# A change to a kernel

A Trainium2 kernel in raw Bass. Each change is traced through the code before it is run; then its result is given, and at the end why.

## The inputs

From the reference program:

~~~python
kernel_name = 'mk_prb_d2_jaxref_r8_a6f717'
~~~

The reference program's inputs, by name, type and shape:

~~~text
L0_attn_hidden_states: float32 [4, 512, 256]
L0_attn_Wq: float32 [256, 256]
L0_attn_Wk: float32 [256, 256]
L0_attn_Wv: float32 [256, 256]
L0_attn_Wo: float32 [256, 256]
L0_attn_gate: float32 [1, 16, 1, 1]
L0_ffn_gate_w: float32 [8, 256]
L0_ffn_gate_proj: float32 [8, 176, 256]
L0_ffn_up_proj: float32 [8, 176, 256]
L0_ffn_down_proj: float32 [8, 256, 176]
L1_attn_log_decay: float32 [16]
L1_attn_Wq: float32 [256, 256]
L1_attn_Wk: float32 [256, 256]
L1_attn_Wv: float32 [256, 256]
L1_attn_Wo: float32 [256, 256]
L1_attn_Wg1: float32 [256, 16]
L1_attn_Wg2: float32 [16, 256]
L1_attn_norm_w: float32 [256]
L1_ffn_w_router: float32 [256, 8]
L1_ffn_w_gate: float32 [8, 256, 512]
L1_ffn_w_up: float32 [8, 256, 512]
L1_ffn_w_down: float32 [8, 512, 256]
~~~

## The kernel

This version passes the check below. Parts that the changes do not touch are left out, as marked.

~~~python
from contextlib import ExitStack
import concourse.bass as bass
from concourse import mybir
F32 = mybir.dt.float32
F32R = mybir.dt.float32r
BF16 = mybir.dt.bfloat16
U32 = mybir.dt.uint32
I32 = mybir.dt.int32
ALU = mybir.AluOpType
ACT = mybir.ActivationFunctionType
AX_X = mybir.AxisListType.X
P = 128
BATCHES = 4
SEQ = 512
TOK = BATCHES * SEQ
TILES = SEQ // P
D = 256
KT = D // P
HEADS = 16
HD = D // HEADS
HG = 4
GROUPS = HEADS // HG
HH = HEADS // KT
EPS = 1e-5
E = 8
F0 = 176
FT0 = E * F0 // P
# ... lines 28 to 30 left out
BLOCKS = 2 * TOK // P + E - 1
STORES1 = 4
PARTS1 = 3
CH = 128
VW = 32
MW = HH * (HD + 1)
Q_PARTS = (0, 0, 1, 0, 2, 1)
K_PARTS = (0, 1, 0, 2, 0, 1)
STACK = len(Q_PARTS) * HD
STACKM = STACK + 2
def three(nc, out, pairs, last=True, start=True):
# ... lines 42 to 45 left out
        mm = nc.tensor.matmul(out, al, bh, start=False, stop=last and i == n - 1, skip_group_check=True)
# ... lines 47 to 56 left out
    def __init__(self, nc, sb, sem):
        self.nc = nc
        self.stats, self.mv = sb("ln_stats", [P, TILES, 6]), sb("ln_mv", [P, TILES, 2])
        self.vare, self.rstd = sb("ln_vare", [P, TILES]), sb("ln_rstd", [P, TILES])
        self.neghalf, self.held = sb("ln_neghalf", [P, TILES]), sb("ln_held", [P, 1])
        self.neghalf_set, self.stats_done, self.mv_done = sem("ln_neghalf"), sem("ln_stats"), sem("ln_mv")
        self.vare_done, self.rstd_done, self.xn_done = sem("ln_vare"), sem("ln_rstd"), sem("ln_xn")
# ... lines 64 to 70 left out
    def rows(self, xacc, b, t):
        return xacc[:, bass.ds(b * TILES + t, 1), :].rearrange("p a d -> p (a d)")
# ... lines 73 to 89 left out
class Routing:
# ... lines 91 to 99 left out
        self.exp_done, self.step, self.comb_done = sem("rt_exp"), sem("rt_step"), sem("rt_comb")
        self.iota_in = sem("rt_iota_in")
    def load(self, sp, io):
        sp.dma_start(self.iota8[:, :, :], io["iota8"].rearrange("p (t e) -> p t e", e=E)).then_inc(self.iota_in, 16)
# ... lines 104 to 151 left out
    def weigh(self, dve, b, comb):
# ... lines 153 to 160 left out
        for i, w in enumerate((self.w1, self.w2)):
            nc.vector.tensor_tensor(self.eq[i][:, :, :], self.eq[i][:, :, :],
                                    w[:, :].unsqueeze(2).to_broadcast((P, TILES, E)), ALU.mult).then_inc(self.step, 1)
        dve.wait_ge(self.step, self.STEPS * b + 8)
# ... lines 165 to 170 stand in the diff
            return ctx.enter_context(nc.sbuf_tensor("a_" + name, shape, dt))
# ... lines 172 to 178 stand in the diff
        wg = [sb(f"wg{i}", [P, KT, E * F0], F32R) for i in range(2)]
        wu = [sb(f"wu{i}", [P, KT, E * F0], F32R) for i in range(2)]
        wd = [sb(f"wd{i}", [P, FT0, D], F32R) for i in range(2)]
        weights = (wqk, wv, wg, wu, wd)
# ... lines 183 to 194 stand in the diff
        h = [sb(f"h{i}", [P, SEQ]) for i in range(2)]
        hh = [[sb(f"hh{i}{j}", [P, SEQ], F32R) for j in range(2)] for i in range(HSLOTS)]
# ... lines 197 to 203 stand in the diff
        ones, xT_ps, xhi, xlo, xf_hi, xf_lo = (sem(n) for n in ("ones", "xT_ps", "xhi", "xlo", "xf_hi", "xf_lo"))
        logits_ps, combT_ps, cT_copied, qk_ps, v_ps, v_copied, kfT_ps, kf_copied, memory_ps, memory_copied = (
            sem(n) for n in ("logits_ps", "combT_ps", "cT_copied", "qk_ps", "v_ps", "v_copied", "kfT_ps", "kf_copied",
                             "memory_ps", "memory_copied"))
        sined, rotated, min_done, exp_done, features = (sem(n) for n in ("sined", "rotated", "min", "exp", "features"))
        part_done, rest_done = [sem(f"part{i}") for i in range(3)], sem("rest")
        v_stored, qf_stored, parts_stored, cT_stored = (sem(n) for n in ("v_st", "qf_st", "parts_st", "cT_st"))
        cbc_in = [sem(f"cbc_in{i}") for i in range(2)]
        gate_up_ps, silu_done, mult_done, weighted, hi_done, lo_done, down_ps = (
# ... lines 213 to 231 left out
        def loop(eng, run):
            with eng.Fori(0, BATCHES - 1) as b:
                run(b, False)
            run(BATCHES - 1, True)
# ... lines 236 to 251 left out
        def run_steps(eng, tile, steps):
            def run(b, last):
# ... lines 254 to 259 stand in the diff
            def load_weights(n, names):
                lo = 0
                for name in names:
                    dst = raw(n, weights[n])
# ... lines 264 to 306 left out
            with sp.Fori(0, BATCHES - 1) as b:
# ... lines 308 to 313 stand in the diff
                s = j % FT0
                pool.wait_ge(hi_done, FT0 * b + j + 1)
# ... lines 316 to 319 left out
            def rest(i):
                def step(n):
                    half = slice(KT * i, KT * (i + 1))
                    pool.wait_ge(part_done[0], 2 * n + i + 1)
                    pool.wait_ge(features, 2 * n + i + 1)
                    nc.gpsimd.tensor_tensor(qk[:, half, :], qk[:, half, :], parts[0][:, half, :],
                                            ALU.subtract).then_inc(rest_done, 1)
                return step
            def third(i):
                def step(n):
                    half = slice(KT * i, KT * (i + 1))
                    pool.wait_ge(part_done[1], 2 * n + i + 1)
                    pool.wait_ge(parts_stored, 48 * n)
                    nc.gpsimd.tensor_tensor(parts[2][:, half, :], qk[:, half, :], parts[1][:, half, :],
                                            ALU.subtract).then_inc(part_done[2], 1)
# ... lines 335 to 338 left out
            steps = {(0, 0): (power,), (8, 0): (rest(0),), (9, 0): (third(0), rest(1)), (10, 0): (third(1),)}
            def split_lo(n):
                pool.wait_ge(w_split, n + 1)
                nc.gpsimd.tensor_tensor(weights[n][1][:, :, :], raw(n, weights[n]), weights[n][0][:, :, :].bitcast(F32),
                                        ALU.subtract).then_inc(w_done[n], 1)
            at_first = dict(steps)
# ... lines 345 to 351 stand in the diff
                act.wait_ge(raw_in[n % 2], RAW_IN[n])
                nc.scalar.activation(weights[n][0][:, :, :], raw(n, weights[n]), ACT.Copy).then_inc(w_split, 1)
# ... lines 354 to 370 left out
                def step(n):
                    half = slice(KT * i, KT * (i + 1))
                    act.wait_ge(min_done, 2 * n + i + 1)
                    nc.scalar.activation(rot[:, half, :], rot[:, half, :], ACT.Exp).then_inc(exp_done, 1)
                return step
            def first(i):
                def step(n):
                    half = slice(KT * i, KT * (i + 1))
                    act.wait_ge(rotated, 2 * n + i + 1)
                    act.wait_ge(parts_stored, 48 * n)
                    nc.scalar.activation(parts[0][:, half, :], qk[:, half, :], ACT.Copy).then_inc(part_done[0], 1)
                return step
            def second(i):
                def step(n):
                    half = slice(KT * i, KT * (i + 1))
                    act.wait_ge(rest_done, 2 * n + i + 1)
                    nc.scalar.activation(parts[1][:, half, :], qk[:, half, :], ACT.Copy).then_inc(part_done[1], 1)
# ... lines 388 to 414 left out
        def _(dve):
# ... lines 416 to 464 left out
                def step(n):
                    half = slice(KT * i, KT * (i + 1))
                    dve.wait_ge(exp_done, 2 * n + i + 1)
                    nc.vector.scalar_tensor_tensor(rot[:, half, :], qk[:, half, :], 0.0, rot[:, half, :],
                                                   ALU.max, ALU.add).then_inc(features, 1)
# ... lines 470 to 479 left out
            def add(b):
                dve.wait_ge(down_ps, FT0 * b + FT0)
                x = xacc[:, bass.ds(b * TILES, TILES), :]
                nc.vector.tensor_tensor(x, psO[:, :, :], x, ALU.add).then_inc(added, 1)
            steps = {(0, 0): (moments,), (1, 0): (normalise,), (2, 0): (split_xT,), (3, 0): (route,), (4, 0): (route_weights,),
# ... lines 485 to 490 stand in the diff
            at_first[8, 0] = (feature(1),)
# ... lines 492 to 500 stand in the diff
            def tile(b, j):
                s = j % FT0
# ... lines 503 to 577 left out
            steps = {(1, 1): (turn_x,), (2, 1): (logits,), (4, 1): (turn_comb,), (5, 1): (project_qk(0),),
# ... lines 579 to 582 left out
            at_first[8, 0] = (lambda n: pe.wait_ge(ones, 2),)
            at_first[6, 2] = (lambda n: pe.wait_ge(w_done[2], 1), lambda n: pe.wait_ge(w_done[3], 1), lambda n: tile(0, 0))
# ... lines 585 to 593 stand in the diff
PAIRS = 2 * TOK // P
CHUNK_LOADS = 2 * len(Q_PARTS) + 4
NC = SEQ // CH
def load_chunk(sp, scratch, chunk, n, landed):
    b, t = n // NC, slice(n % NC * CH, (n % NC + 1) * CH)
    for op, dst, parts in ((0, chunk["qst"], Q_PARTS), (1, chunk["kst"], K_PARTS)):
        for i, part in enumerate(parts):
# ... lines 601 to 608 left out
def middle(nc, io, scratch, keep):
    with ExitStack() as ctx:
        def sb(name, shape, dt=F32):
            return ctx.enter_context(nc.sbuf_tensor("b_" + name, shape, dt))
        def sem(name):
            return stage_semaphore(nc, keep, "b_" + name)
        def sems(name, n):
            return [sem(f"{name}{i}") for i in range(n)]
# ... lines 617 to 630 stand in the diff
        gates = sb("gates", [P, 2, HEADS])
        after, before = sb("after", [P, P]), sb("before", [P, 1])
        rel, causal = sb("rel", [P, P]), sb("causal", [P, P])
# ... lines 634 to 640 stand in the diff
        wr = [sb(f"wr{i}", [P, KT, RW], F32R) for i in range(2)]
        qf = sb("qf", [P, KT, SEQ])
        scale, both = sb("scale", [P, 2, HEADS]), sb("both", [P, 2, D])
# ... lines 644 to 647 left out
        xT = [sb(f"xT{i}", [P, KT, SEQ], F32R) for i in range(2)]
        half = sb("half", [P, KT, SEQ])
        parts = [sb(f"part{i}", [P, KT, SEQ], BF16) for i in range(3)]
        v32 = sb("v32", [P, TILES, HEADS, VW])
        low, lowT, sg = sb("low", [P, TILES, HD]), sb("lowT", [HD, SEQ]), sb("sg", [P, TILES, D])
        qd, kd = sb("qd", [P, KT, SEQ]), sb("kd", [P, TILES, D])
# ... lines 654 to 661 left out
        inrow = probs[0][:, :, :].rearrange("p h n -> p (h n)").bitcast(BF16).rearrange("p (j n) -> p j n", n=P)
        spare = probs[1][:, :, :].rearrange("p h n -> p (h n)").bitcast(BF16)
        inblk = spare[:, 0:PAIRS * B].rearrange("p (j n) -> p j n", n=B)
        ids = spare[:, PAIRS * B:3 * PAIRS * B].rearrange("p (j n) -> p j n", n=2 * B)
        rows0, rows1 = (vst[g][:, :, :].rearrange("p t n -> p (t n)") for g in range(2))
        chosen = rows0[:, 0:PAIRS * E].rearrange("p (j e) -> p j e", e=E)
        place = rows0[:, PAIRS * E:(PAIRS + T) * E].rearrange("p (t e) -> p t e", e=E)
        above = rows0[:, (PAIRS + T) * E:(PAIRS + 2 * T) * E].rearrange("p (e t) -> p e t", t=T)
        passed = rows1[:, 0:B * E].rearrange("p (n e) -> p n e", e=E)
        psE = [ctx.enter_context(nc.psum_tensor(f"b_psE{i}", [P, SEQ], F32)) for i in range(2)]
        psM = ctx.enter_context(nc.psum_tensor("b_psM", [P, 2, SEQ], F32))
# ... lines 673 to 685 stand in the diff
            sem(n) for n in ("qf_in", "heads_ps", "recips", "scaled", "terms", "combined"))
# ... lines 687 to 691 left out
        part_done = sems("part", 3)
        part_stored, stored = keep["part_stored"], keep["stored"]
        cast, rank_ps, routed, rows_done, invert_ps, put_done, early_in = (
            sem(n) for n in ("cast", "rank_ps", "routed", "rows", "invert_ps", "put", "early_in"))
# ... lines 696 to 710 stand in the diff
                batch(b + 1, b, False)
            batch(BATCHES - 1, BATCHES - 2, True)
            for slot in ALONE:
                for step in steps.get(slot, ()):
                    step(BATCHES - 1)
        ALONE = (*range(9), 10, 9, 11, "rank", 12, 15, 14, 13, "invert")
        def alone(n):
            return isinstance(n, int) and n == BATCHES - 1
        def second(n):
            return psM if alone(n) else psX
# ... lines 721 to 735 stand in the diff
                    sp.wait_ge(max_in[(g - 1) % GROUPS], before)
                sp.dma_start(scratch["max"], nmT[i][:, :]).then_inc(max_out, 16)
# ... lines 738 to 746 stand in the diff
                             (gates[:, 1, :], io["gate_attn"].to_broadcast((P, HEADS)))):
                sp.dma_start(dst, src).then_inc(consts_in, 16)
            routing.load(sp, io)
            for dst, src in ((rqk[:, :, 0:D], "Wq1"), (rqk[:, :, D:2 * D], "Wk1"), (rkv[:, :, 0:D], "Wk1"),
                             (rkv[:, :, D:2 * D], "Wv1"), (rr[:, :, 0:E], "router1"), (rr[:, :, E:RW], "Wg1"),
# ... lines 752 to 760 stand in the diff
                if g == 1:
                    sp.wait_ge(heads_ps, TILES * b)
                    sp.dma_start(qf[:, :, :], scratch["qf"][b].rearrange("k p n -> p k n")).then_inc(qf_in, 16)
                for k in range(TILES - 1):
# ... lines 765 to 771 stand in the diff
                sp.dma_start(scratch["qd"][n].rearrange("k p n -> p k n"), qd[:, :, :]).then_inc(stored, 16)
                for j in range(3):
                    sp.wait_ge(part_done[j], 2 * n + 1)
# ... lines 775 to 794 left out
            def store_last(n):
# ... lines 796 to 800 left out
                else:
                    store_kd(n)
                    store_k(n)
# ... lines 804 to 809 stand in the diff
                        sp.dma_start(dst, io[name].rearrange("(k p) n -> p k n", p=P) if name == "Wo1" else
                                     io[name].to_broadcast((P, D)) if name == "norm_w" else io[name]).then_inc(early_in, 16)
                    for c in range(2):
                        load_chunk(sp, scratch, chunk[c], c, early_in)
# ... lines 814 to 823 left out
        def _(pool):
            def attend(b, g, last, beside):
                for k in range(TILES):
                    beside(k)
            def combine(t):
                def step(n):
                    pool.wait_ge(terms, TILES * n + t + 1)
                    if t == 0:
                        pool.wait_ge(xn_stored, 16 * n)
                    nc.gpsimd.tensor_tensor(combined[:, t, :], both[:, 0, :], both[:, 1, :], ALU.add).then_inc(combined_done, 1)
# ... lines 834 to 843 left out
                def step(n):
                    pool.wait_ge(part_done[0], 2 * n + i + 1)
                    if i == 0:
                        pool.wait_ge(qd_done, n + 1)
                    nc.gpsimd.tensor_tensor(half[:, :, :], half[:, :, :], parts[0][:, :, :], ALU.subtract).then_inc(rest_done, 1)
                return step
            def third(n):
                pool.wait_ge(part_done[1], 2 * n + 1)
                nc.gpsimd.tensor_tensor(parts[2][:, :, :], half[:, :, :], parts[1][:, :, :], ALU.subtract).then_inc(part_done[2], 1)
            def third_key(n):
                if alone(n):
# ... lines 855 to 863 stand in the diff
            nc.gpsimd.memset(v32[:, :, :, HD:VW], 0.0).then_inc(padded, 1)
            for i, (dst, src) in enumerate(((wqk, rqk), (wkv, rkv), (wr, rr))):
                pool.wait_ge(w_hi, i + 1)
# ... lines 867 to 873 left out
        def _(act):
# ... lines 875 to 894 left out
                def step(n):
                    act.wait_ge(half_ps, 2 * n + i + 1)
                    act.wait_ge(part_done[2], 2 * n + i)
                    nc.scalar.activation(half[:, :, :], psX[:, :, :], ACT.Silu).then_inc(half_done, 1)
# ... lines 899 to 933 left out
            def silu_v(n):
# ... lines 935 to 955 stand in the diff
                for h in range(HG):
# ... lines 957 to 971 stand in the diff
                for t in range(TILES):
                    if ahead:
                        reduce(G + 2, g % 2, t)
                    if t == 0 and not (last and g == GROUPS - 1):
                        dve.wait_ge(max_out, 16 * G)
                        dve.wait_ge(nmT_ready, G + 2)
# ... lines 978 to 984 stand in the diff
                nc.vector.tensor_copy(outT[:, g, :], psV[:, :]).then_inc(out_copied, 1)
# ... lines 986 to 1115 left out
            def invert(n):
# ... lines 1117 to 1127 left out
                nc.vector.scalar_tensor_tensor(put[:, :], slot_id[:, :], 1.0, slot_pad[:, :],
                                               ALU.subtract, ALU.add).then_inc(put_done, 1)
# ... lines 1130 to 1154 stand in the diff
                if t == 0 and heads[0] == 0:
                    pe.wait_ge(stack_in[g], LOADED * (b + 1))
                for h in heads:
                    pe.wait_ge(rows_used[h % 2], 8 * n + 2 * t + h // 2)
                    nc.tensor.matmul(psM[:, h % 2, :], qst[g][0:STACK, h, t * P:(t + 1) * P], kst[g][0:STACK, h, :],
                                     start=True, stop=True).then_inc(rows_ready, 1)
            def turn_max(n, i):
                pe.wait_ge(negmax_parts, n + 1)
                pe.wait_ge(nmT_copied, n)
                for t in range(TILES):
                    mm = nc.tensor.transpose(psN[0:2 * HG, t * P:(t + 1) * P],
                                             nmparts[i][:, t, :, :].rearrange("p a h -> p (a h)"), identb[:, :])
                mm.then_inc(nmT_ready, 1)
# ... lines 1168 to 1311 left out
            def invert(n):
                pe.wait_ge(rows_done, 2)
                for j in range(PAIRS):
                    if j % (PAIRS // 4) == 0:
                        pe.wait_ge(rows_done, 3 + j // (PAIRS // 4))
# ... lines 1317 to 1330 stand in the diff
                pe.wait_ge(w_lo, 3)
            loop(pe, attend, {0: (heads(0),), 1: (heads(1),), 2: (heads(2),), 3: (heads(3),), 4: (turn_combined,), 5: (project_out,),
# ... lines 1333 to 1342 left out
    steps = []
# ... lines 1344 to 1352 left out
    first, tail = 7, 3
    order = [("light", *step) for step in steps[:first]]
    rest = steps[first:]
    order += [("turn", 0, 0), ("turn", 1, 0), ("gate", 0, 0), ("up", 0, 0), ("turn", 2, 0)]
    slots, used, given = BLOCKS * 5, 0, 0
# ... lines 1358 to 1367 left out
def layer1_main(nc, io, scratch, keep, out):
    with ExitStack() as ctx:
        def sb(name, shape, dt=F32):
            return ctx.enter_context(nc.sbuf_tensor("d_" + name, shape, dt))
        def ps(name, shape):
            return ctx.enter_context(nc.psum_tensor("d_" + name, shape, F32))
        def sem(name):
            return stage_semaphore(nc, keep, "d_" + name)
        def sems(name, n):
            return [sem(f"{name}{i}") for i in range(n)]
        xacc, hot, wts = keep["xacc"], keep["hot"], keep["wts"]
        decay, cdec = keep["decay"], keep["cdec"]
# ... lines 1380 to 1382 left out
        xT = [sb(f"xT{i}", [P, KT, P]) for i in range(2)]
# ... lines 1384 to 1387 left out
        put, take, expert, chunk = keep["put"], keep["take"], keep["expert"], keep["chunk"]
        qst, kst, v, kd, sg, qd = ([c[n] for c in chunk] for n in ("qst", "kst", "v", "kd", "sg", "qd"))
        ident, sel, blockmask, normw, wo = (keep[n] for n in ("ident", "sel16", "blockmask", "normw", "wo1"))
# ... lines 1391 to 1393 left out
        state, update = sb("state", [P, KT, P]), sb("update", [P, KT, P])
# ... lines 1395 to 1404 left out
        scores_ps, probs_done, probs_used = sems("scores_ps", GROUPS), sems("probs", GROUPS), sem("probs_used")
# ... lines 1406 to 1411 left out
        order = main_order()
# ... lines 1413 to 1703 left out
def two_layers(nc, io, out):
    with ExitStack() as ctx:
        def sb(name, shape, dt=F32):
            return ctx.enter_context(nc.sbuf_tensor(name, shape, dt))
        def dram(name, shape, dt=F32):
            return nc.dram_tensor("scratch_" + name, shape, dt, kind="Internal").ap()
        scratch = {
# ... lines 1711 to 1720 left out
            "xn1": dram("xn1", (BATCHES, SEQ, D)),
            "ys1": dram("ys1", (2 * TOK + BLOCKS * P, D)),
# ... lines 1723 to 1728 stand in the diff
            keep["hot"] = [inner.enter_context(nc.sbuf_tensor(f"hot{i}", [P, TOK // P, E], F32)) for i in range(2)]
            keep["wts"] = [inner.enter_context(nc.sbuf_tensor(f"wts{i}", [P, TOK // P], F32)) for i in range(2)]
            keep["stored"], keep["part_stored"], keep["xn_stored"] = (
# ... lines 1732 to 1748 stand in the diff
def constants():
# ... lines 1750 to 1766 left out
    c['after'] = np.tile((p + 1).astype(np.float32), (128, 1))
# ... lines 1768 to 1795 left out
    io = {}
    for name, a in arrays.items():
        io[name] = nc.dram_tensor(f"in_{name}_dram", a.shape, mybir.dt.from_np(a.dtype), kind="ExternalInput").ap()
# ... lines 1799 to 1802 left out
~~~

## The check

Each version is built for the chip and then run in the instruction-level simulator with its race detector on. The run must end, and the outputs must be finite and agree with the reference within bounds. A version can fail by a data race, a semaphore race, a deadlock, NaN or inf, wrong values, a read of memory that it has not written, or a refusal by the build. The simulator fills memory that was never written with NaN and refuses most reads of bytes that still belong to an earlier tile.

## Change 1, to the kernel above

~~~diff
--- before.py
+++ after.py
@@ -165,6 +165,38 @@
         nc.vector.tensor_tensor(comb, self.eq[0][:, :, :], self.eq[1][:, :, :], ALU.add).then_inc(self.comb_done, 1)
 FAHEAD = 2
 FRONT_TILES = FT0 // 2 + 1
+FIRST = 2
+GROUP_LOADS = 2 * len(Q_PARTS) + 1
+def load_group(sp, scratch, keep, b, g):
+    for op, dst, order in ((0, keep["qst"], Q_PARTS), (1, keep["kst"], K_PARTS)):
+        for i, part in enumerate(order):
+            row = (g % 2) * HG * HD
+            src = scratch["parts"][b, part, KT * op + g // 2, row:row + HG * HD, :]
+            sp.dma_start(dst[g][i * HD:(i + 1) * HD, :, :],
+                         src.rearrange("(h d) t -> d h t", d=HD)).then_inc(keep["first"].stack_in[g], 16)
+    sp.dma_start(keep["vst"][g][:, :, :], scratch["v"][b, :, g * HG * VW:(g + 1) * HG * VW]
+                 .rearrange("(t p) n -> p t n", p=P)).then_inc(keep["first"].stack_in[g], 16)
+class Maxima:
+    def __init__(self, nc, sb):
+        self.nc = nc
+        self.negmax = [sb(f"negmax{i}", [P, TILES, HG]) for i in range(2)]
+        self.nmparts = [sb(f"nmparts{i}", [P, TILES, 2, HG], BF16) for i in range(2)]
+        self.nmT = [sb(f"nmT{i}", [2 * HG, SEQ], BF16) for i in range(2)]
+        self.stack_in, self.max_in = ([nc.alloc_semaphore(f"{n}{g}") for g in range(GROUPS)] for n in ("stack_in", "max_in"))
+        self.max_out, self.rows_ready = nc.alloc_semaphore("max_out"), nc.alloc_semaphore("rows_ready")
+        self.rows_used = [nc.alloc_semaphore(f"rows_used{i}") for i in range(2)]
+        self.negmax_hi, self.negmax_parts = nc.alloc_semaphore("negmax_hi"), nc.alloc_semaphore("negmax_parts")
+        self.nmT_ready, self.nmT_copied = nc.alloc_semaphore("nmT_ready"), nc.alloc_semaphore("nmT_copied")
+    def split_max(self, dve, n, i, reused=True):
+        nc = self.nc
+        if reused:
+            dve.wait_ge(self.nmT_ready, n - 1)
+        for used in self.rows_used:
+            dve.wait_ge(used, 8 * n + 8)
+        nc.vector.tensor_copy(self.nmparts[i][:, :, 0, :], self.negmax[i][:, :, :]).then_inc(self.negmax_hi, 1)
+        dve.wait_ge(self.negmax_hi, n + 1)
+        nc.vector.tensor_tensor(self.nmparts[i][:, :, 1, :], self.negmax[i][:, :, :], self.nmparts[i][:, :, 0, :],
+                                ALU.subtract).then_inc(self.negmax_parts, 1)
 def layer0_front(nc, io, scratch, keep):
     with ExitStack() as ctx:
         def sb(name, shape, dt=F32):
@@ -172,7 +204,7 @@
         def sem(name):
             return stage_semaphore(nc, keep, "a_" + name)
         xacc, mem = keep["xacc"], keep["mem"]
-        ident, cos, sin, = sb("ident", [P, P]), sb("cos", [P, SEQ]), sb("sin", [P, SEQ])
+        ident, cos, sin, = keep["ident"], sb("cos", [P, SEQ]), sb("sin", [P, SEQ])
         headmask = sb("headmask", [P, MW])
         wqk = [sb(f"wqk{i}", [P, KT, 2 * D], F32R) for i in range(2)]
         wv = [sb(f"wv{i}", [P, KT, D + E], F32R) for i in range(2)]
@@ -183,12 +215,11 @@
         norm, routing = Norm(nc, sb, sem), Routing(nc, sb, sem)
         xn = sb("xn", [P, TILES, D])
         kf = xn
-        xT = [sb(f"xT{i}", [P, KT, SEQ], F32R) for i in range(2)]
+        xT, qk, rot, parts, v32 = (keep[n] for n in ("xT", "qk", "rot", "parts", "v32"))
+        parts = [*parts, sb("part2", [P, 2 * KT, SEQ], BF16)]
+        first, identb = keep["first"], keep["identb"]
+        qst, kst, vst = keep["qst"], keep["kst"], keep["vst"]
         xTf = [sb(f"xTf{i}", [P, KT, SEQ], F32R) for i in range(2)]
-        qk = sb("qk", [P, 2 * KT, SEQ])
-        rot = sb("rot", [P, 2 * KT, SEQ])
-        parts = [sb(f"part{i}", [P, 2 * KT, SEQ], BF16) for i in range(3)]
-        v32 = sb("v32", [P, TILES, HEADS, VW])
         comb = sb("comb", [P, TILES, E])
         cT = sb("cT", [E, SEQ])
         cbc = sb("cbc", [P, FT0 * SEQ])
@@ -197,7 +228,7 @@
         psT = ctx.enter_context(nc.psum_tensor("a_psT", [P, 2, SEQ], F32))
         psG = ctx.enter_context(nc.psum_tensor("a_psG", [P, 4, SEQ], F32))
         psO = ctx.enter_context(nc.psum_tensor("a_psO", [P, TILES, D], F32))
-        ident_in = sem("ident_in")
+        ident_in, identb_done, ones_set = sem("ident_in"), sem("identb"), sem("ones_set")
         consts_in, x0_in, x_in, w_split = (sem(n) for n in ("consts_in", "x0_in", "x_in", "w_split"))
         w_done = [sem(f"w_done{n}") for n in range(len(weights))]
         raw_in = [sem(f"raw_in{i}") for i in range(2)]
@@ -254,6 +285,8 @@
                 for t in tiles(b, last, tile, steps):
                     pass
             return run
+        def first_products(t):
+            return range(HG * (t - FIRST), min(HG * (t - FIRST + 1), 2 * 16)) if t >= FIRST else ()
         block = ctx.enter_context(nc.Block())
         @block.sync
         def _(sp):
@@ -308,6 +341,18 @@
                 front(b + 1)
             for done, n in ((v_stored, 1), (qf_stored, 1), (parts_stored, 3), (cT_stored, 1)):
                 sp.wait_ge(done, 16 * n * BATCHES)
+            sp.wait_ge(part_done[2], 2 * BATCHES)
+            sp.wait_ge(kfT_ps, BATCHES)
+            sp.wait_ge(memory_ps, BATCHES)
+            sp.wait_ge(xf_hi, BATCHES)
+            sp.wait_ge(xf_lo, BATCHES)
+            for g in range(GROUPS):
+                load_group(sp, scratch, keep, 0, g)
+            sp.wait_ge(first.nmT_copied, 1)
+            sp.dma_start(scratch["max"], first.nmT[0][:, :]).then_inc(first.max_out, 16)
+            sp.wait_ge(first.max_out, 16)
+            sp.dma_start(qst[0][STACK:STACKM, :, :],
+                         scratch["max"].rearrange("(a h) t -> a h t", a=2)).then_inc(first.max_in[0], 16)
         @block.gpsimd
         def _(pool):
             def tile(b, j):
@@ -345,7 +390,24 @@
             at_first[1, 0] = tuple(lambda b, n=n: split_lo(n) for n in (2, 3))
             at_first[6, 1] = (lambda b: split_lo(4),)
             start(tile, at_first)
-            loop(pool, run_steps(pool, tile, steps))
+            def ones_rows(g):
+                if g == 0:
+                    for done, n in ((qf_stored, 1), (parts_stored, 3)):
+                        pool.wait_ge(done, 16 * n * BATCHES)
+                    pool.wait_ge(kfT_ps, BATCHES)
+                    pool.wait_ge(v_ps, BATCHES)
+                    pool.wait_ge(xf_lo, BATCHES)
+                    pool.wait_ge(features, 2 * BATCHES)
+                    pool.wait_ge(part_done[1], 2 * BATCHES)
+                    pool.wait_ge(part_done[2], 2 * BATCHES)
+                pool.wait_ge(lo_done, FT0 * (BATCHES - 1) + FIRST + g + FAHEAD + 1)
+                nc.gpsimd.memset(kst[g][STACK:STACKM, :, :], 1.0).then_inc(ones_set, 1)
+                pool.wait_ge(ones_set, g + 1)
+            def run(b, last):
+                for t in tiles(b, last, tile, steps):
+                    if last and FIRST <= t < FIRST + GROUPS:
+                        ones_rows(t - FIRST)
+            loop(pool, run)
         @block.scalar
         def _(act):
             def split_hi(n):
@@ -485,6 +547,7 @@
                      (5, 0): (copy_cT,), (6, 0): (rotate(0),), (7, 0): (rotate(1),), (7, 1): (feature(0),), (8, 0): (feature(1), copy_xTf),
                      (10, 0): (memory,)}
             dve.wait_ge(x0_in, 16)
+            dve.wait_ge(ident_in, 16)
             at_first = dict(steps)
             at_first[0, 1] = (lambda n: split_lo(0), lambda n: split_lo(1))
             at_first[2, 1] = (copy_xTf,)
@@ -492,9 +555,23 @@
             at_first[5, 1] = (lambda n: dve.wait_ge(consts_in, 48), lambda n: dve.wait_ge(ones, 2))
             start(tile, at_first)
             dve.wait_ge(x_in, 16 * (BATCHES - 1))
+            def first_maxima(p):
+                n, t, h = p // 16, p // HG % TILES, p % HG
+                dve.wait_ge(first.rows_ready, p + 1)
+                nc.vector.tensor_reduce(first.negmax[n][:, t, h:h + 1], psT[:, h % 2, :], AX_X, ALU.max,
+                                        negate=True).then_inc(first.rows_used[h % 2], 1)
+                if p % 16 == 15:
+                    first.split_max(dve, n, n, False)
+                if p == 19:
+                    dve.wait_ge(first.nmT_ready, 1)
+                    nc.vector.tensor_copy(first.nmT[0][:, :], psT[0:2 * HG, 0, 0:SEQ // 2].bitcast(BF16)).then_inc(first.nmT_copied, 1)
             def run(b, last):
-                run_steps(dve, tile, steps)(b, last)
+                for t in tiles(b, last, tile, steps):
+                    if last:
+                        for p in first_products(t):
+                            first_maxima(p)
                 add(b)
+            nc.vector.tensor_copy(identb[:, :], ident[:, :]).then_inc(identb_done, 1)
             loop(dve, run)
         @block.tensor
         def _(pe):
@@ -585,9 +662,32 @@
             at_first[7, 2] = (lambda n: tile(0, 1),)
             start(None, at_first)
             pe.wait_ge(w_done[4], 1)
+            def first_rows(p):
+                n, t, h = p // 16, p // HG % TILES, p % HG
+                if p == 0:
+                    pe.wait_ge(memory_copied, KT * BATCHES)
+                if p % 16 == 0:
+                    pe.wait_ge(first.stack_in[n], 16 * GROUP_LOADS)
+                if p == 20:
+                    pe.wait_ge(identb_done, 1)
+                    pe.wait_ge(first.negmax_parts, 1)
+                    pe.wait_ge(first.rows_used[0], p // 2)
+                    for i in range(TILES):
+                        mm = nc.tensor.transpose(psT[0:2 * HG, 0, i * P // 2:(i + 1) * P // 2].bitcast(BF16),
+                                                 first.nmparts[0][:, i, :, :].rearrange("p a h -> p (a h)"), identb[:, :])
+                    mm.then_inc(first.nmT_ready, 1)
+                    pe.wait_ge(first.nmT_copied, 1)
+                pe.wait_ge(first.rows_used[h % 2], 2 * (p // HG) + h // 2)
+                nc.tensor.matmul(psT[:, h % 2, :], qst[n][0:STACK, h, t * P:(t + 1) * P], kst[n][0:STACK, h, :],
+                                 start=True, stop=True).then_inc(first.rows_ready, 1)
             def run(b, last):
                 for t in tiles(b, last, tile, steps):
+                    ahead = first_products(t) if last else ()
+                    for p in ahead[:2]:
+                        first_rows(p)
                     down(b, t)
+                    for p in ahead[2:]:
+                        first_rows(p)
             loop(pe, run)
 RW = E + HD
 PSLOTS = 2
@@ -617,14 +717,10 @@
         xacc, mem, hot, wts = keep["xacc"], keep["mem"], keep["hot"], keep["wts"]
         decay, cdec = keep["decay"], keep["cdec"]
         put, take, expert, chunk = keep["put"], keep["take"], keep["expert"], keep["chunk"]
-        ident, identb = keep["ident"], sb("identb", [P, P], BF16)
-        qst = [sb(f"qst{g}", [STACKM, HG, SEQ], BF16) for g in range(GROUPS)]
-        kst = [sb(f"kst{g}", [STACKM, HG, SEQ], BF16) for g in range(GROUPS)]
-        vst = [sb(f"vst{g}", [P, TILES, HG * VW]) for g in range(GROUPS)]
+        ident, identb, first = keep["ident"], keep["identb"], keep["first"]
+        qst, kst, vst = keep["qst"], keep["kst"], keep["vst"]
         probs = [sb(f"probs{k}", [P, HG, SEQ]) for k in range(PSLOTS)]
-        negmax = [sb(f"negmax{i}", [P, TILES, HG]) for i in range(2)]
-        nmparts = [sb(f"nmparts{i}", [P, TILES, 2, HG], BF16) for i in range(2)]
-        nmT = [sb(f"nmT{i}", [2 * HG, SEQ], BF16) for i in range(2)]
+        negmax, nmparts, nmT = first.negmax, first.nmparts, first.nmT
         outT = sb("outT", [P, GROUPS, SEQ])
         norm, routing = Norm(nc, sb, sem), Routing(nc, sb, sem)
         sel = sb("sel", [P, HG * (HD + 1)])
@@ -634,7 +730,7 @@
         ldrows, ldall = sb("ldrows", [P, KT]), sb("ldall", [P, HEADS])
         qdec, kdec = sb("qdec", [P, KT, P]), sb("kdec", [P, HEADS])
         wo, wg2 = sb("wo", [P, KT, D]), sb("wg2", [HD, D])
-        rqk, rkv = outT[:, 0:KT, :], outT[:, KT:2 * KT, :]
+        rqk, rkv = sb("rqk", [P, KT, 2 * D]), sb("rkv", [P, KT, 2 * D])
         rr = sb("rr", [P, KT, RW])
         wqk = [sb(f"wqk{i}", [P, KT, 2 * D], F32R) for i in range(2)]
         wkv = [sb(f"wkv{i}", [P, KT, 2 * D], F32R) for i in range(2)]
@@ -673,13 +769,11 @@
         psV = ctx.enter_context(nc.psum_tensor("b_psV", [P, SEQ], F32))
         psN = ctx.enter_context(nc.psum_tensor("b_psN", [P, SEQ], BF16))
         psX = ctx.enter_context(nc.psum_tensor("b_psX", [P, 2, SEQ], F32))
-        ident_in, ones, identb_done = sem("ident_in"), sem("ones"), sem("identb")
-        stack_in, max_in, max_out = sems("stack_in", GROUPS), sems("max_in", GROUPS), sem("max_out")
+        stack_in, max_in, max_out = first.stack_in, first.max_in, first.max_out
         scores_ready, scores_used = sem("scores_ready"), sems("scores_used", 2)
         probs_used = sem("probs_used")
-        rows_ready, rows_used = sem("rows_ready"), sems("rows_used", 2)
-        negmax_hi, negmax_parts = sem("negmax_hi"), sem("negmax_parts")
-        nmT_ready, nmT_copied, out_copied = sem("nmT_ready"), sem("nmT_copied"), sem("out_copied")
+        rows_ready, rows_used, negmax_parts = first.rows_ready, first.rows_used, first.negmax_parts
+        nmT_ready, nmT_copied, out_copied = first.nmT_ready, first.nmT_copied, sem("out_copied")
         consts_in, weights_in, w_hi, w_lo, tables, masked, g_done, omg_done, padded = (
             sem(n) for n in ("consts_in", "weights_in", "w_hi", "w_lo", "tables", "masked", "g_done", "omg_done", "padded"))
         qf_in, heads_ps, recips, scaled, terms, combined_done = (
@@ -696,15 +790,16 @@
         EARLY = 16 * (len(keep["consts"]) + 2 * CHUNK_LOADS)
         low_ps, low_done, lowT_ps, lowT_done, gate_ps, gate_done, kk_ps, kk_done, v_ps, v_done = (
             sem(n) for n in ("low_ps", "low", "lowT_ps", "lowT", "gate_ps", "gate", "kk_ps", "kk", "v_ps", "v"))
-        LOADED = 16 * (2 * len(Q_PARTS) + 1)
+        LOADED = 16 * GROUP_LOADS
         CONSTS, WEIGHTS = 8 * 16, 8 * 16
         TABLES = HEADS + KT + 2
         STORES, PARTS = 16 * STORES1, 16 * PARTS1
         SLOTS = GROUPS * TILES
-        def loop(eng, attend, steps, ready=lambda: None):
+        def loop(eng, attend, steps, ready=lambda: None, setup={}):
             def batch(b, beside, last):
                 for g in range(GROUPS):
-                    attend(b, g, last, lambda k: [step(beside) for step in steps.get(TILES * g + k, ()) if beside is not None])
+                    attend(b, g, last, lambda k: [step() for step in setup.get(TILES * g + k, ())] if beside is None else
+                           [step(beside) for step in steps.get(TILES * g + k, ())])
             batch(0, None, False)
             ready()
             with eng.Fori(0, BATCHES - 2) as b:
@@ -721,15 +816,6 @@
         block = ctx.enter_context(nc.Block())
         @block.sync
         def _(sp):
-            def load(b, g):
-                for op, dst, order in ((0, qst, Q_PARTS), (1, kst, K_PARTS)):
-                    for i, part in enumerate(order):
-                        row = (g % 2) * HG * HD
-                        src = scratch["parts"][b, part, KT * op + g // 2, row:row + HG * HD, :]
-                        sp.dma_start(dst[g][i * HD:(i + 1) * HD, :, :],
-                                     src.rearrange("(h d) t -> d h t", d=HD)).then_inc(stack_in[g], 16)
-                sp.dma_start(vst[g][:, :, :], scratch["v"][b, :, g * HG * VW:(g + 1) * HG * VW]
-                             .rearrange("(t p) n -> p t n", p=P)).then_inc(stack_in[g], 16)
             def send_max(n, g, i, before=None):
                 sp.wait_ge(nmT_copied, n)
                 if before is not None:
@@ -738,9 +824,6 @@
                 sp.wait_ge(max_out, 16 * n)
                 sp.dma_start(qst[g][STACK:STACKM, :, :],
                              scratch["max"].rearrange("(a h) t -> a h t", a=2)).then_inc(max_in[g], 16)
-            load(0, 0)
-            sp.dma_start(ident[:, :], io["ident"]).then_inc(ident_in, 16)
-            load(0, 1)
             for dst, src in ((sel[:, :], io["sel17"]), (after[:, :], io["after"]), (rel[:, :], io["rel"]), (causal[:, :], io["causal"]),
                              (before[:, :], io["before"]), (ldrows[:, :], io["log_decay_rows"]),
                              (ldall[:, :], io["log_decay"].to_broadcast((P, HEADS))),
@@ -752,9 +835,6 @@
                              (wo[:, :, :], "Wo0")):
                 sp.dma_start(dst, io[src].rearrange("(k p) n -> p k n", p=P)).then_inc(weights_in, 16)
             sp.dma_start(wg2[:, :], io["Wg2"]).then_inc(weights_in, 16)
-            load(0, 2)
-            send_max(1, 0, 0)
-            load(0, 3)
             def attend(b, g, last, beside):
                 if not (last and g == GROUPS - 1):
                     send_max(GROUPS * b + g + 2, (g + 1) % GROUPS, (g + 1) % 2, 16 * b + 16)
@@ -765,7 +845,7 @@
                     beside(k)
                 if not last:
                     sp.wait_ge(probs_used, TILES * (GROUPS * b + g + 1))
-                    load(b + 1, g)
+                    load_group(sp, scratch, keep, b + 1, g)
                 beside(TILES - 1)
             def store_q(n):
                 sp.wait_ge(qd_done, n + 1)
@@ -804,6 +884,7 @@
                     store_v(n)
             def early(n):
                 if alone(n):
+                    sp.wait_ge(probs_used, SLOTS * BATCHES)
                     sp.wait_ge(stored, STORES)
                     sp.wait_ge(part_stored, 2 * PARTS)
                     for dst, name in keep["consts"]:
@@ -855,9 +936,6 @@
                     pool.wait_ge(part_done[1], 2 * n + 2)
                     nc.gpsimd.tensor_tensor(parts[2][:, :, :], half[:, :, :], parts[1][:, :, :],
                                             ALU.subtract).then_inc(part_done[2], 1)
-            for g in range(GROUPS):
-                nc.gpsimd.memset(kst[g][STACK:STACKM, :, :], 1.0).then_inc(ones, 1)
-            pool.wait_ge(ones, GROUPS)
             norm.setup(pool)
             nc.gpsimd.memset(onesb[:, :], 1.0).then_inc(padded, 1)
             nc.gpsimd.memset(ones8[:, :], 1.0).then_inc(padded, 1)
@@ -935,21 +1013,30 @@
                 act.wait_ge(v_ps, n + 1)
                 nc.scalar.activation(v32[:, :, :, 0:HD], second(n)[:, :, :].rearrange("p a (t h d) -> p (a t) h d", t=2, d=HD),
                                      ACT.Silu).then_inc(v_done, 1)
-            act.wait_ge(consts_in, CONSTS)
-            nc.scalar.activation(gates[:, 1, :], gates[:, 1, :], ACT.Sigmoid).then_inc(g_done, 1)
-            for k in range(KT):
-                nc.scalar.activation(qdec[:, k, :], after[:, :], ACT.Exp, scale=ldrows[:, k:k + 1]).then_inc(tables, 1)
-            nc.scalar.activation(kdec[:, :], ldall[:, :], ACT.Exp, scale=before[:, 0:1]).then_inc(tables, 1)
-            nc.scalar.activation(cdec[:, :], ldrows[:, :], ACT.Exp, scale=float(CH)).then_inc(tables, 1)
-            for n in range(HEADS):
-                nc.scalar.activation(decay[:, n, :], rel[:, :], ACT.Exp, scale=ldall[:, n:n + 1]).then_inc(tables, 1)
-            act.wait_ge(weights_in, WEIGHTS)
-            act.wait_ge(padded, 3)
-            for dst, src in ((wqk, rqk), (wkv, rkv), (wr, rr)):
-                nc.scalar.activation(dst[0][:, :, :], src[:, :, :], ACT.Copy).then_inc(w_hi, 1)
+            def tables_small():
+                act.wait_ge(consts_in, CONSTS)
+                nc.scalar.activation(gates[:, 1, :], gates[:, 1, :], ACT.Sigmoid).then_inc(g_done, 1)
+                for k in range(KT):
+                    nc.scalar.activation(qdec[:, k, :], after[:, :], ACT.Exp, scale=ldrows[:, k:k + 1]).then_inc(tables, 1)
+                nc.scalar.activation(kdec[:, :], ldall[:, :], ACT.Exp, scale=before[:, 0:1]).then_inc(tables, 1)
+                nc.scalar.activation(cdec[:, :], ldrows[:, :], ACT.Exp, scale=float(CH)).then_inc(tables, 1)
+            def tables_decay(i):
+                def step():
+                    for n in range(HG * i, HG * (i + 1)):
+                        nc.scalar.activation(decay[:, n, :], rel[:, :], ACT.Exp, scale=ldall[:, n:n + 1]).then_inc(tables, 1)
+                return step
+            def weights_hi(dst, src):
+                def step():
+                    act.wait_ge(weights_in, WEIGHTS)
+                    act.wait_ge(padded, 3)
+                    nc.scalar.activation(dst[0][:, :, :], src[:, :, :], ACT.Copy).then_inc(w_hi, 1)
+                return step
             loop(act, attend, {4: (copy_combT,), 8: (copy_xT,), 9: (silu_half(0),), 10: (first_part_beside,), 11: (first_part_last, second_part, gap_exp),
                                12: (silu_half(1),), 13: (gate,), 14: (first_key, silu_kk),
-                               15: (silu_v,), "invert": (second_key,)})
+                               15: (silu_v,), "invert": (second_key,)},
+                 setup={4: (tables_small,), 5: (tables_decay(0),), 6: (tables_decay(1),), 7: (tables_decay(2),),
+                        8: (tables_decay(3),), 9: (weights_hi(wqk, rqk),), 10: (weights_hi(wkv, rkv),),
+                        11: (weights_hi(wr, rr),)})
         @block.vector
         def _(dve):
             def reduce(n, i, t):
@@ -957,15 +1044,6 @@
                     dve.wait_ge(rows_ready, 16 * n + HG * t + h + 1)
                     nc.vector.tensor_reduce(negmax[i][:, t, h:h + 1], psM[:, h % 2, :], AX_X, ALU.max,
                                             negate=True).then_inc(rows_used[h % 2], 1)
-            def split_max(n, i, reused=True):
-                if reused:
-                    dve.wait_ge(nmT_ready, n - 1)
-                for used in rows_used:
-                    dve.wait_ge(used, 8 * n + 8)
-                nc.vector.tensor_copy(nmparts[i][:, :, 0, :], negmax[i][:, :, :]).then_inc(negmax_hi, 1)
-                dve.wait_ge(negmax_hi, n + 1)
-                nc.vector.tensor_tensor(nmparts[i][:, :, 1, :], negmax[i][:, :, :], nmparts[i][:, :, 0, :],
-                                        ALU.subtract).then_inc(negmax_parts, 1)
             def attend(b, g, last, beside):
                 G = GROUPS * b + g
                 ahead = not (last and g >= GROUPS - 2)
@@ -978,7 +1056,7 @@
                         nc.vector.tensor_copy(nmT[(g + 1) % 2][:, :], psN[0:2 * HG, :]).then_inc(nmT_copied, 1)
                     beside(t)
                     if t == TILES - 1 and ahead:
-                        split_max(G + 2, g % 2)
+                        first.split_max(dve, G + 2, g % 2)
                 dve.wait_ge(probs_used, TILES * (G + 1))
                 if g == 0:
                     dve.wait_ge(heads_ps, TILES * b)
@@ -1130,25 +1208,15 @@
                 dve.wait_ge(put_done, 2)
                 nc.vector.tensor_scalar(take[:, :], put[:, :], TOK - 1, None, ALU.bitwise_and).then_inc(put_done, 1)
                 routing.weigh_pair(dve, n, wts)
-            dve.wait_ge(ident_in, 16)
-            nc.vector.tensor_copy(identb[:, :], ident[:, :]).then_inc(identb_done, 1)
-            for t in range(TILES):
-                reduce(0, 0, t)
-            split_max(0, 0, reused=False)
-            for t in range(TILES):
-                reduce(1, 1, t)
-                if t == 0:
-                    dve.wait_ge(nmT_ready, 1)
-                    nc.vector.tensor_copy(nmT[0][:, :], psN[0:2 * HG, :]).then_inc(nmT_copied, 1)
-            split_max(1, 1, reused=False)
-            dve.wait_ge(g_done, 1)
-            nc.vector.tensor_scalar(gates[:, 0, :], gates[:, 1, :], -1.0, 1.0, ALU.mult, ALU.add).then_inc(omg_done, 1)
-            dve.wait_ge(omg_done, 1)
-            dve.wait_ge(tables, TABLES)
-            dve.wait_ge(w_lo, 3)
+            def ready():
+                dve.wait_ge(g_done, 1)
+                nc.vector.tensor_scalar(gates[:, 0, :], gates[:, 1, :], -1.0, 1.0, ALU.mult, ALU.add).then_inc(omg_done, 1)
+                dve.wait_ge(omg_done, 1)
+                dve.wait_ge(tables, TABLES)
+                dve.wait_ge(w_lo, 3)
             loop(dve, attend, {0: (weigh_terms(0),), 1: (weigh_terms(1),), 2: (weigh_terms(2),), 3: (weigh_terms(3),), 4: (tables_for_ranks,), 5: (residual,), 6: (moments,),
                                7: (normalise,), 8: (split_xT,), 10: (copy_low, add_picks), 11: (copy_lowT,), "rank": (rank,), 12: (route_weights,),
-                               13: (first_part,), 15: (third_part, decay_k_beside), 14: (second_part, decay_k_last), "invert": (invert,)})
+                               13: (first_part,), 15: (third_part, decay_k_beside), 14: (second_part, decay_k_last), "invert": (invert,)}, ready)
         @block.tensor
         def _(pe):
             def rows(n, g, t, b, heads):
@@ -1317,14 +1385,6 @@
                     mm = nc.tensor.matmul(psE[0][:, 0:2 * B], inrow[:, j, :], ids[:, j, :],
                                           start=j == 0, stop=j == PAIRS - 1, skip_group_check=True)
                 mm.then_inc(invert_ps, 1)
-            for t in range(TILES):
-                rows(0, 0, t, 0, range(HG))
-            pe.wait_ge(identb_done, 1)
-            for t in range(TILES):
-                rows(1, 1, t, 0, range(HG))
-                if t == 0:
-                    turn_max(0, 0)
-            pe.wait_ge(ones, GROUPS)
             def ready():
                 pe.wait_ge(consts_in, CONSTS)
                 pe.wait_ge(weights_in, WEIGHTS)
@@ -1723,6 +1783,24 @@
         }
         keep = {"xacc": sb("xacc", [P, TOK // P, D]), "semaphores": []}
         with ExitStack() as inner:
+            def early(name, shape, dt=F32):
+                return inner.enter_context(nc.sbuf_tensor(name, shape, dt))
+            keep["qk"], keep["rot"] = early("qk", [P, 2 * KT, SEQ]), early("rot", [P, 2 * KT, SEQ])
+            keep["parts"] = [early(f"part{i}", [P, 2 * KT, SEQ], BF16) for i in range(2)]
+            keep["xT"] = [early(f"xT{i}", [P, KT, SEQ], F32R) for i in range(2)]
+            keep["v32"] = early("v32", [P, TILES, HEADS, VW])
+            keep["ident"], keep["identb"] = early("ident", [P, P]), early("identb", [P, P], BF16)
+            keep["first"] = Maxima(nc, early)
+            def words(t):
+                return t[:, :, :].rearrange("p a n -> p (a n)")
+            half = HG * SEQ // 2
+            stacks = [words(keep[n])[:, i * half:(i + 1) * half].bitcast(BF16) for n in ("qk", "rot") for i in range(2)]
+            stacks += [words(t) for t in keep["parts"]]
+            stacks += [words(t).bitcast(BF16) for t in keep["xT"]]
+            keep["qst"], keep["kst"] = ([t.rearrange("p (h n) -> p h n", h=HG) for t in stacks[i::2]] for i in range(2))
+            values = keep["v32"][:, :, :, :].rearrange("p t h w -> p (t h w)")
+            quarter = TILES * HG * VW
+            keep["vst"] = [values[:, g * quarter:(g + 1) * quarter].rearrange("p (t n) -> p t n", t=TILES) for g in range(GROUPS)]
             keep["mem"] = inner.enter_context(nc.sbuf_tensor("mem", [P, BATCHES * KT, MW], F32))
             layer0_front(nc, io, scratch, keep)
             end_stage(nc, keep)
@@ -1732,17 +1810,19 @@
                 nc.alloc_semaphore(n) for n in ("stored", "part_stored", "xn_stored"))
             keep["decay"] = inner.enter_context(nc.sbuf_tensor("decay", [P, HEADS, CH], F32))
             keep["cdec"] = inner.enter_context(nc.sbuf_tensor("cdec", [P, KT], F32))
-            def early(name, shape, dt=F32):
-                return inner.enter_context(nc.sbuf_tensor(name, shape, dt))
             keep["put"], keep["take"], keep["expert"] = (early(n, [P, BLOCKS + 1], dt) for n, dt in
                                                          (("put", U32), ("take", U32), ("expert", I32)))
-            keep["ident"], keep["sel16"], keep["blockmask"] = early("ident", [P, P]), early("sel16", [P, HG * HD]), early("blockmask", [P, P])
+            keep["sel16"], keep["blockmask"] = early("sel16", [P, HG * HD]), early("blockmask", [P, P])
             keep["normw"], keep["wo1"] = early("normw", [P, D]), early("wo1", [P, KT, D])
             keep["consts"] = ((keep["sel16"][:, :], "sel16"), (keep["blockmask"][:, :], "blockmask"),
                               (keep["normw"][:, :], "norm_w"), (keep["wo1"][:, :, :], "Wo1"))
-            keep["chunk"] = [{n: early(f"chunk_{n}{i}", shape, dt) for n, shape, dt in
-                              (("qst", [STACK, HEADS, CH], BF16), ("kst", [STACK, HEADS, CH], BF16), ("v", [P, HEADS, VW], F32),
-                               ("kd", [P, D], F32), ("sg", [P, D], F32), ("qd", [P, D], F32))} for i in range(2)]
+            rows = stacks[4].bitcast(F32)
+            keep["chunk"] = [{"qst": stacks[2 * i][0:STACK, :].rearrange("p (h n) -> p h n", h=HEADS),
+                              "kst": stacks[2 * i + 1][0:STACK, :].rearrange("p (h n) -> p h n", h=HEADS),
+                              "v": values[:, 2 * i * SEQ:(2 * i + 1) * SEQ].rearrange("p (h w) -> p h w", w=VW),
+                              "kd": values[:, (2 * i + 1) * SEQ:(2 * i + 1) * SEQ + D],
+                              "sg": values[:, (2 * i + 1) * SEQ + D:(2 * i + 2) * SEQ],
+                              "qd": rows[:, i * D:(i + 1) * D]} for i in range(2)]
             middle(nc, io, scratch, keep)
             end_stage(nc, keep)
             layer1_main(nc, io, scratch, keep, out)
~~~

### Trace

1. Hunks in order.
 - Adds `load_group`, `Maxima` (negmax, nmparts, nmT and raw semaphores) and `split_max`.
 - Front: `ident`, xT, qk, rot, two of the parts and v32 now come from `keep`. The qst/kst/vst views are taken too, with semaphores `identb` and `ones_set`.
 - Front sp: loads four groups at its end, then sends the first max.
 - Front pool: `ones_rows`. Front DVE: `first_maxima`, identb copy. Front PE: `first_rows` in psT.
 - Middle: takes stacks and maxima from `keep`. rqk/rkv get their own tensors.
 - Middle: `loop` gains `setup`, the loads and prologues go, ACT tables move into batch 0, and `early` gains a `probs_used` wait.
 - two_layers: stacks are views of qk, rot, parts and xT; vst are views of v32; `chunk` is now views of stacks and v32.

2. View shapes. qk is 4*512 = 2048 words, split in halves of 1024 words, each 2048 bf16 = HG*SEQ. The parts give 2048 bf16 each, and each xT 1024 words = 2048 bf16. Eight stacks result. qst = stacks 0,2,4,6 (qk low, rot low, part0, xT0); kst = qk high, rot high, part1, xT1. vst[g] is v32 words 512g to 512g+511. All divisions are whole.

3. Do the front loads overwrite live data? sp waits for the v, qf, parts and cT stores, then `part_done[2]`, `kfT_ps`, `memory_ps`, `xf_hi`, `xf_lo`, all at batch-3 counts. The batch-3 front runs in trip b=2, so the last trip holds none of it. The increments of `memory_ps` are in left-out lines; one per batch makes the wait complete. Nothing printed contradicts it.

4. Ones rows. The memset covers partitions 96 and 97 of kst, and the loads cover 0 to 95, so they are disjoint. Start 96 is a quadrant start. The `lo_done` wait for g=3 is 33+2+3+2+1 = 41, under the final 44. At g=0 it is 38, tiles 0 to 4 of the last batch, which pool has issued at t=2 if `tiles` runs the tile before yielding; that generator is left out. `ones_set` is waited each time.

5. Products: t=2 gives p 0..3, t=6 gives 16..19, t=9 gives 28..31, t=10 none. p=0 waits `rows_used[0]`>=0. p=14 (t=3, h=2) waits `rows_used[0]`>=7, which p=0,2,..,12 supply. p=31 waits `rows_used[1]`>=15, supplied by 1..29. `stack_in` is 16*13 = 208, and `load_group` issues 12+1 DMAs.

6. Transpose at p=20. `rows_used[0]`>=10 is reached by evens 0..18, so bank 0 is free while bank 1 may still be read; different banks do not collide. Output is 4 pieces of 64 words, bitcast to 128 bf16. DVE copies words 0:256 as 512 bf16 after `nmT_ready` 1, and PE waits `nmT_copied` 1. Can this lock? DVE stops after p=19 at t=6. PE reaches p=20 at t=7 after tile 9, whose psG slot was freed by the tile-7 work that DVE issued earlier. `negmax_parts` 1 came at p=15. No cycle appears.

7. Counts carried to the middle: rows_ready 32, rows_used 16 each, negmax_parts 2, nmT_ready 1, nmT_copied 1, max_out 16, max_in[0] 16, stack_in 208. The removed prologue left the same values. At G=0 DVE waits `nmT_ready` 2 and sp `nmT_copied` 2, as before. The removed `ones` and `identb_done` waits fall across `end_stage`.

8. Setup on ACT. In batch 0 slots 4 to 11 run tables and the three high splits. Pool waits `w_hi` 1..3, and DVE and PE wait for tables or `w_lo` in `ready` after batch 0. TABLES = 2+1+1+16 = 20 = HEADS+KT+2. This closes; rqk no longer shares outT, which batch 0 now writes.

9. Space. Middle drops 26 KiB of chunk and gains 8 KiB for rqk/rkv. Front adds about 2.5 KiB; its total depends on HSLOTS, which is left out. With three slots the printed tensors come near 206,900 bytes, under about 208 KiB.

10. Now the chunk views, with one question: who else uses those bytes when `early` writes them? `"v": values[:, 2*i*SEQ:(2*i+1)*SEQ]` for i=0 is words 0..511, exactly vst[0]. `"kd"` is words 512..767 and `"sg"` words 768..1023, together exactly vst[1]. The unchanged middle lines say `rows0, rows1 = (vst[g]...)`. `chosen` takes rows0 words 0..255, `place` and `above` follow, and `passed` takes rows1 0..B*E. With B about BLOCKS = 2*2048/128+7 = 39, that is 312 words. So the routing tables of the last batch now lie on chunk 0's v, kd and sg. Before the change chunk had its own tensors.

11. What orders them? `early` waits `probs_used` SLOTS*BATCHES = 64, `stored` STORES = 64 and `part_stored` 2*PARTS. `probs_used` covers attention's reads of qst, kst and vst. `stored` 64 and `part_stored` 96 cover only batch 0's DRAM rows. None of them names `rows_done`, `rank_ps`, `routed`, `invert_ps` or `put_done`. Right after, `load_chunk(sp, scratch, chunk[c], c, early_in)` starts DMAs into vst[0] and vst[1].

12. When are the tables used? They can live in vst only once batch-3 attention is over, that is in the ALONE part: DVE runs 0..8, 10, 9, 11, "rank", 12, 15, 14, 13, "invert". PE's `invert` waits `rows_done` from 2 up to 6, so routing work is live until the end. The slot of `early` on sp is in left-out lines. An early slot lets the DMA land before or during "rank". The load and DVE's writes and reads of `chosen`, `place`, `above` and `passed` are thus unordered by the printed waits.

13. Other chunk views: chunk 0 qst/kst lie on qk, chunk 1's on rot, and qd on part0 (qst[2]). Their users in the middle are attention products, which `probs_used` closes. Chunk 1's v, kd and sg lie on vst[2] and vst[3], which hold no routing rows. Only chunk 0's v, kd and sg are open.

14. Weighing. The moved maxima, counters and banks close. The fault met first is the chunk-0 DMA into vst[0]/vst[1] against the routing tables in `rows0`/`rows1`, with no wait on a routing semaphore. The race detector should report that before wrong routing values appear. What remains doubtful is the unseen slot of `early` and layer1_main's space. The forecast is a data race in the middle stage's last batch.

Verdict before the run: it fails with a data race (chance of passing: 36 in 100).

### Result

The version failed with a data race.

~~~text
RaceCondition: Single-core race (core 0)
WRITE(v32) without proper synchronization with prior op WRITE(v32) that updates b_early_in to 272, but this WRITE only waited on b_early_in >= 0 since its last clear or decrement (512 increments before that are not counted). The prior op is SDMA packets on HWDGE queue of SP (qSPDynamicHW) engines 0,1,2,3,4,5,6,7,8,9,10,11,12,13,14,15 (#422 on engine 0).
Prior Instruction I-2585 :  SP DMACopy out=[dt.float32@v32_set:[[2048, 128], [1, 512]]] in=[dt.float32@scratch_v1_set:[[512, 128], [1, 512]]] queue=qSPDynamicHW mode=Copy oob_is_err=True cce_op=AluOpType.bypass single_packet=False ant_dge_precooked=True  update:S[b_early_in]+=16
Current Instruction I-4485 : DVE TensorTensor wait:S[b_routed]>=6 out=[dt.float32@v32_set+384:[[2048, 128], [1, 128]]] in=[dt.float32@b_counts_set:[[8, 128], [1, 8], [0, 16]], dt.float32@b_over_set:[[16, 128], [0, 8], [1, 16]]] op=AluOpType.is_gt  update:S[b_routed]++1
~~~

## Trying a fix

Steps 10 and 11 found this fault. Prior I-2585 is chunk 0's `v` load into v32 words 0 to 511, raising `b_early_in` to 272 = 16*(4+12+1); current I-4485 writes `above` at word 384 after `b_routed` 6. Stack 5, `kst[2]`, holds no chunk view and can hold both tables.

~~~diff
--- before.py
+++ after.py
@@ -760,5 +760,5 @@
         inblk = spare[:, 0:PAIRS * B].rearrange("p (j n) -> p j n", n=B)
         ids = spare[:, PAIRS * B:3 * PAIRS * B].rearrange("p (j n) -> p j n", n=2 * B)
-        rows0, rows1 = (vst[g][:, :, :].rearrange("p t n -> p (t n)") for g in range(2))
+        rows0, rows1 = (kst[2][:, 2 * g:2 * g + 2, :].rearrange("p h n -> p (h n)").bitcast(F32) for g in range(2))
         chosen = rows0[:, 0:PAIRS * E].rearrange("p (j e) -> p j e", e=E)
         place = rows0[:, PAIRS * E:(PAIRS + T) * E].rearrange("p (t e) -> p t e", e=E)
~~~

Each half of `kst[2]` is 2*512 bf16, or 512 words, as large as the old `vst[g]`; `chosen`, `place` and `above` end at word 512. The early loads leave these bytes alone, and DVE waits for `probs_used` 64 before the lone steps. No space or count changes. Left-out lines may alias `kst[2]` or let another engine write a table sooner, and layer1_main has not yet run with its chunk views, so a second fault may follow. Chance of passing: 70 in 100.

The patched version passed the check.

The run confirms that moving `rows0` and `rows1` to `kst[2]` passes this check; it was not run on a chip. The patch cures the fault: no chunk view touches those bytes, so no wait is added and no overlap or part of the change is given up. `rows1` was moved too, but no run tested its half alone. The feared aliases in left-out lines and in layer1_main did not show.

## Why change 1 failed

The rule that decides the case is that two accesses of the same bytes, at least one of them a write, must be ordered; between a DMA and a DVE instruction that takes a wait, direct or through other waits. It comes from the code and the message: the waits in `early` (`probs_used`, `stored`, `part_stored`) cover attention and batch 0's stores, and DVE's wait on `b_routed` covers no load.

Before the change, chunk had its own tensors, so routing could reuse `vst`. The Trainium skill's DMA page says that a DMA is known to have landed only by its full semaphore count. A chip could lose chunk 0's v or corrupt the tables (not run).

The trace in hindsight. The forecast of a data race was right, and for the real cause. Steps 10 to 12 decided it.

Step 12 rested on the left-out slot of `early`, step 10 on B being BLOCKS, step 9 on HSLOTS, and step 6 on unseen psG slots. The failing run settles that the load and the DVE write are unordered. The patched version, which allocates nothing new, settles the space doubts and the front's moved products for this check. The overlap of `rows1` with kd and sg is not in the message; it is likely the same fault.

To carry over. When a separate buffer becomes a view of older storage, list every other alias of those bytes, scratch tables included, and check that the new writer and each alias's users are ordered by a wait.
